# A change to a kernel

A Trainium2 kernel in raw Bass. Each change is traced through the code before it is run; then its result is given, and at the end why.

## The inputs

The reference program's inputs, by name, type and shape:

~~~text
x: float32 [512, 512]
src: int32 [16384]
dst: int32 [16384]
edge_type_4: int32 [16384]
edge_weight: float32 [16384]
L0_gnn_W: float32 [512, 512]
L0_gnn_b: float32 [512]
L0_gnn_diffusion_weights: float32 [4]
L1_gnn_W_self: float32 [512, 512]
L1_gnn_b_self: float32 [512]
L1_gnn_W_rel: float32 [4, 512, 512]
L1_gnn_b_rel: float32 [4, 512]
L1_gnn_ln1_g: float32 [512]
L1_gnn_ln1_b: float32 [512]
L1_gnn_ln2_g: float32 [512]
L1_gnn_ln2_b: float32 [512]
L1_gnn_W_ffn1: float32 [512, 1024]
L1_gnn_b_ffn1: float32 [1024]
L1_gnn_W_ffn2: float32 [1024, 512]
L1_gnn_b_ffn2: float32 [512]
L2_gnn_weight: float32 [512, 512]
L2_gnn_bias: float32 [512]
L3_gnn_Wl1: float32 [512, 512]
L3_gnn_bl1: float32 [512]
L3_gnn_Wr1: float32 [512, 512]
L3_gnn_Wl2: float32 [512, 512]
L3_gnn_bl2: float32 [512]
L3_gnn_Wr2: float32 [512, 512]
~~~

## The kernel

This version passes the check below. Parts that the changes do not touch are left out, as marked.

~~~python
from contextlib import ExitStack
import concourse.bass as bass
from concourse import mybir
F32 = mybir.dt.float32
F32R = mybir.dt.float32r
BF16 = mybir.dt.bfloat16
F16 = mybir.dt.float16
I32 = mybir.dt.int32
ALU = mybir.AluOpType
ACT = mybir.ActivationFunctionType
AX = mybir.AxisListType
PE, DVE = mybir.EngineType.PE, mybir.EngineType.DVE
P = 128
N = 512
D = 512
E = 16384
R = 4
NT = N // P
KT = D // P
CH = E // P
# ... lines 21 to 38 stand in the diff
    with ExitStack() as keep:
        def sem(name):
# ... lines 41 to 47 stand in the diff
        psum = [keep.enter_context(nc.psum_tensor(f"bank{i}", [P, 512], F32)) for i in range(8)]
        eye = sb("eye", [P, 2 * N - P], F32)
        eps = sb("eps", [P, 1], F32)
        slow_flag = sb("slow_flag", [P, 1], I32)
        def load_flag(engine, kind):
            return engine.to_reg(nc.values_load_multi_w_load_instructions(
                slow_flag[0:1, 0:1], [kind], min_val=0, max_val=1,
                skip_runtime_bounds_check_because="the chip writes 0 or 1")[1][0])
        build_matrices(nc, sem, wall, x, ident, ones, eye, eps, slow_flag, load_flag, psum, x_in, src_in, dst_in, typ_in,
                       wgt_in, w0_in, b0_in)
        run_blocks(nc, sem, wall, x, ident, ones, eye, eps, load_flag, psum, x_in, dw_in, wself_in, bself_in, wrel_in, brel_in,
                   g1_in, be1_in, g2_in, be2_in, wf1_in, bf1_in, wf2_in, bf2_in, w2_in, b2_in,
                   wl1_in, bl1_in, wr1_in, wl2_in, bl2_in, wr2_in, out)
def build_matrices(nc, sem, wall, x, ident, ones, eye, eps, slow_flag, load_flag, psum, x_in, src_in, dst_in, typ_in,
                   wgt_in, w0_in, b0_in):
    with ExitStack() as ctx:
# ... lines 64 to 76 stand in the diff
        viol = sb("viol", [P, 4], F32)
        first_chunk = sb("first_chunk", [P, NW], I32)
        stats = sb("stats0", [P, NT, 6], F32)
        mean_var = sb("mean_var0", [P, NT, 2], F32)
# ... lines 81 to 87 stand in the diff
        h = room[3][:, 0:NT * D].rearrange("p (t n) -> p t n", t=NT)
        taken = [0]
        def small(*shape):
            size = 1
            for n in shape:
                size *= n
            ap = room[1][:, taken[0]:taken[0] + size]
            taken[0] += size
            return ap.rearrange("p (a b) -> p a b", a=shape[0]) if len(shape) == 2 else ap
        e_int = small(3, P).bitcast(I32)
        e_wgt = small(P)
# ... lines 99 to 110 stand in the diff
        const_set, const_ready = sem("const_set"), sem("const_ready")
        iota_ready, eye_set = sem("iota_ready"), sem("eye_set")
        edges_ready, edges_t_ready = sem("edges_ready"), sem("edges_t_ready")
        cmp_ready, cmp_sum_ready, plan_ready = sem("cmp_ready"), sem("cmp_sum_ready"), sem("plan_ready")
# ... lines 115 to 126 stand in the diff
            return nc.values_load_multi_w_load_instructions(
                first_chunk[0:1, bass.ds(i * UNROLL, UNROLL)], [kind], min_val=0, max_val=CH - WC,
                skip_runtime_bounds_check_because="clamped to that on the chip")[1]
        block = ctx.enter_context(nc.Block())
        @block.sync
        def _(sp):
            sp.dma_start(e_int[:, 0, :], dst_in.rearrange(chunked, e=P)).then_inc(dst_loaded, 16)
            sp.wait_ge(next_set, 1)
            sp.dma_start(next_dst_i[0:CH - 1, :], dst_in.rearrange(chunked, e=P)[1:CH, 0:1],
                         allow_slow_non_contiguous=True).then_inc(next_loaded, 16)
            sp.dma_start(x[:], x_in.rearrange("(t p) f -> p t f", p=P)).then_inc(x_loaded, 16)
            sp.dma_start(w0, w0_in.rearrange("(k p) n -> p k n", p=P)).then_inc(w0_loaded, 16)
        @block.gpsimd
# ... lines 140 to 171 stand in the diff
            act.dma_start(e_int[:, 2, :], typ_in.rearrange(chunked, e=P)).then_inc(typ_loaded, 16)
            act.dma_start(e_wgt, wgt_in.rearrange(chunked, e=P)).then_inc(wgt_loaded, 16)
            act.wait_ge(const_ready, 4)
            for t in range(NT):
# ... lines 176 to 182 left out
            for t in range(NT):
                act.wait_ge(t_ready, t + 1)
                act.activation(h_t[:, :, t * P:(t + 1) * P], t_bank[t % 2][:].rearrange("p (k n) -> p k n", k=KT),
                               ACT.Copy).then_inc(t_out, 1)
            act.wait_ge(plan_ready, 2)
# ... lines 188 to 213 stand in the diff
            def link(ins):
                links[0] += 1
                ins.then_inc(chain_sem, 1)
                dve.wait_ge(chain_sem, links[0])
            dve.wait_ge(dst_loaded, 16)
            dve.tensor_copy(e_f32[:, 0, :], e_int[:, 0, :]).then_inc(edges_ready, 1)
            dve.wait_ge(src_loaded, 16)
            dve.tensor_copy(e_f32[:, 1, :], e_int[:, 1, :]).then_inc(edges_ready, 1)
            dve.wait_ge(typ_loaded, 16)
            dve.scalar_tensor_tensor(e_f32[:, 2, :], e_int[:, 2, :], float(N), e_int[:, 0, :], ALU.mult, ALU.add)\
                .then_inc(edges_ready, 1)
            dve.wait_ge(edges_ready, 1)
            dve.wait_ge(const_ready, 3)
            dve.tensor_scalar(chunk_cmp[:, 0, :], win_lo[:], e_f32[:, 0, P - 1:P], None, ALU.is_gt).then_inc(cmp_ready, 1)
            link(dve.tensor_scalar(span[:, 0, :], win_lo[:], float(WD), None, ALU.add))
            dve.tensor_scalar(chunk_cmp[:, 1, :], span[:, 0, :], e_f32[:, 0, 0:1], None, ALU.is_gt).then_inc(cmp_ready, 1)
            dve.wait_ge(next_loaded, 16)
            link(dve.tensor_copy(next_dst[:], next_dst_i[:]))
            dve.tensor_tensor(viol[:, 1:2], e_f32[:, 0, P - 1:P], next_dst[:], ALU.is_gt).then_inc(cmp_ready, 1)
            link(dve.tensor_tensor(disorder[:, 0:P - 1], e_f32[:, 0, 0:P - 1], e_f32[:, 0, 1:P], ALU.is_gt))
            dve.tensor_reduce(viol[:, 0:1], disorder[:, 0:P - 1], AX.X, ALU.add).then_inc(cmp_ready, 1)
            dve.wait_ge(x_loaded, 16)
            for t in range(NT):
                link(dve.bn_stats(stats[:, t, :], x[:, t, :]))
                dve.bn_aggr(mean_var[:, t, :], stats[:, t, :]).then_inc(var_ready, 1)
            dve.wait_ge(std_ready, NT)
            link(dve.reciprocal(rstd[:], std[:]))
# ... lines 241 to 249 stand in the diff
            link(dve.tensor_copy(part_b[:, 1, :], rest[:, 0, :]))
            link(dve.tensor_tensor(rest[:, 1, :], rest[:, 0, :], part_b[:, 1, :], ALU.subtract))
            link(dve.tensor_copy(part_b[:, 2, :], rest[:, 1, :]))
            link(dve.tensor_copy(parts[:].rearrange("p c v -> p v c"), part_b))
# ... lines 254 to 293 stand in the diff
                for m in range(NT):
# ... lines 295 to 306 stand in the diff
                dve.memset(slow_src, 0.0).then_inc(slow_free, 1)
                with dve.Fori(0, R) as r:
                    with dve.Fori(0, CH) as c:
# ... lines 310 to 327 stand in the diff
            pe.wait_ge(edges_ready, 2)
            pe.transpose(edge_bank[:, 0:P], e_f32[:, 1, :], ident[:]).then_inc(edges_t_ready, 1)
            pe.wait_ge(edges_ready, 3)
            pe.transpose(edge_bank[:, P:2 * P], e_f32[:, 2, :], ident[:]).then_inc(edges_t_ready, 1)
# ... lines 332 to 337 stand in the diff
                .then_inc(cmp_sum_ready, 1)
            for t in range(NT):
                pe.wait_ge(h_ready, t + 1)
                if t >= 2:
                    pe.wait_ge(t_out, t - 1)
                for k in range(KT):
                    ins = pe.transpose(t_bank[t % 2][:, k * P:(k + 1) * P], h[:, t, k * P:(k + 1) * P], ident[:])
                ins.then_inc(t_ready, 1)
            pe.wait_ge(w0_loaded, 16)
            for m in range(NT):
                pe.wait_ge(t_out, m + 1)
                for k in range(KT):
                    ins = pe.matmul(proj_bank[m][:], h_t[:, k, m * P:(m + 1) * P], w0[:, k, :],
                                    start=(k == 0), stop=(k == KT - 1))
                ins.then_inc(proj_ready, 1)
            pe.wait_ge(plan_ready, 2)
            slow = load_flag(pe, PE)
# ... lines 355 to 396 stand in the diff
                for t in range(NT):
                    pe.matmul(psum[NT + t][:], zeros[:, 0:P], zeros, start=True, stop=False)
                with pe.Fori(0, R) as r:
# ... lines 400 to 410 stand in the diff
                        ins = pe.matmul(psum[t][:], zeros[:, 0:P], zeros, start=False, stop=True)
                    ins.then_inc(slow_sum, 1)
                    pe.wait_ge(slow_out, r * NT + NT)
                for t in range(NT):
                    ins = pe.matmul(psum[NT + t][:], zeros[:, 0:P], zeros, start=False, stop=True)
                ins.then_inc(slow_cnt, 1)
# ... lines 417 to 422 left out
def run_blocks(nc, sem, wall, x, ident, ones, eye, eps, load_flag, psum, x_in, dw_in, wself_in, bself_in, wrel_in, brel_in,
               g1_in, be1_in, g2_in, be2_in, wf1_in, bf1_in, wf2_in, bf2_in, w2_in, b2_in,
               wl1_in, bl1_in, wr1_in, wl2_in, bl2_in, wr2_in, out):
    with ExitStack() as ctx:
        def sb(name, shape, dt):
            return ctx.enter_context(nc.sbuf_tensor(name, shape, dt))
        slots = sb("slots", [P, 8, KT * D], F32)
        def place(n, k=KT):
            return slots[:, n:n + k // KT, :].rearrange("p a (k n) -> p (a k) n", k=KT)
        wself, wrel = place(1), [place(2 + r) for r in range(R)]
        msg = [place(6), place(7), place(0), place(1)]
        wgt_sum = place(7)
        wf1 = slots[:, 2:4, :].rearrange("p a n -> p (a n)").rearrange("p (k n) -> p k n", k=KT)
        wf2 = place(4, GT)
        hid = place(6, GT)
        w2 = place(0)
# ... lines 439 to 446 stand in the diff
        hi = [sb(f"hi{i}", [P, NT, D], F32R) for i in range(2)]
        lo = [sb(f"lo{i}", [P, NT, D], F32R) for i in range(2)]
        cnt_r = sb("cnt_r", [P, NT, N], F32R)
        both_ways = sb("both_ways", [P, 2, N], F32)
        bias = sb("bias", [P, 6 + R, D], F32)
        bself, g1, be1, g2, be2, bf2 = (bias[:, i, :] for i in range(6))
        brel = [bias[:, 6 + r, :] for r in range(R)]
# ... lines 454 to 469 left out
        inv_cnt = sb("inv_cnt", [P, N], F32)
# ... lines 471 to 473 left out
        wrel_loaded = [sem(f"wrel{r}_loaded") for r in range(R)]
# ... lines 475 to 477 left out
        cnt_r_ready = sem("cnt_r_ready")
        wgt_add, self_biased, ffn_biased, ln2_biased = sem("wgt_add"), sem("self_biased"), sem("ffn_biased"), sem("ln2_biased")
# ... lines 480 to 502 left out
        main, t_bank, cnt_bank, misc_bank = psum[0:4], psum[4:6], psum[6], psum[7]
        hop_bank = [None, psum[0:4], psum[4:8], psum[0:4]]
# ... lines 505 to 510 left out
        def _(sp):
            sp.dma_start(dw[:], row(dw_in)).then_inc(dw_loaded, 16)
            sp.dma_start(wself, tiled(wself_in)).then_inc(wself_loaded, 16)
            for to, of in ((bself, bself_in), (g1, g1_in), (be1, be1_in), (g2, g2_in), (be2, be2_in), (bf2, bf2_in)):
                sp.dma_start(to, row(of)).then_inc(rows_loaded, 16)
            for r in range(R):
# ... lines 517 to 522 left out
            for r in range(R):
                sp.dma_start(wrel[r], tiled(wrel_in[r])).then_inc(wrel_loaded[r], 16)
            sp.wait_ge(msg_ready, R * NT)
# ... lines 526 to 538 left out
            sp.wait_ge(out_stored, 16 * NT)
        @block.gpsimd
        def _(pool):
            for t in range(NT):
# ... lines 543 to 553 stand in the diff
                pool.tensor_tensor(h[:, t, :], h[:, t, :], bself, ALU.add).then_inc(self_biased, 1)
                pool.wait_ge(h_ready[TO_REL], t + 1)
                pool.tensor_tensor(x[:, t, :], x[:, t, :], be2, ALU.add).then_inc(ln2_biased, 1)
            pool.wait_ge(msg_out, R * NT)
            for to, of in ((b2, b2_in), (bl1, bl1_in), (bl2, bl2_in)):
                pool.dma_start(to, row(of)).then_inc(late_rows_loaded, 16)
            for t in range(NT):
                pool.wait_ge(t_ready, use_of(H_FFN, t) + 1)
                pool.tensor_tensor(h[:, t, :], h[:, t, :], bf2, ALU.add).then_inc(ffn_biased, 1)
            pool.wait_ge(late_rows_loaded, 16 * 3)
            for t in range(NT):
                pool.wait_ge(h_ready[TO_GCN], t + 1)
                pool.tensor_tensor(x[:, t, :], x[:, t, :], b2, ALU.add).then_inc(gcn_biased, 1)
            for t in range(NT):
                pool.wait_ge(h_ready[TO_SAGE], t + 1)
                pool.wait_ge(split_hi[0], t + 1)
                pool.tensor_tensor(x[:, t, :], x[:, t, :], bl2, ALU.add).then_inc(sage_biased, 1)
        @block.scalar
        def _(act):
# ... lines 573 to 579 left out
            def empty(use, to):
                act.wait_ge(t_ready, use + 1)
                act.activation(to, t_bank[use % 2][:].rearrange("p (a n) -> p a n", n=to.shape[-1]) if len(to.shape) == 3
                               else t_bank[use % 2][:], ACT.Copy).then_inc(t_out, 1)
# ... lines 584 to 587 left out
            for m in range(NT):
                act.activation(hi[0][:, m, :], x[:, m, :], ACT.Copy).then_inc(hi_ready, 1)
            act.wait_ge(inv_row_ready, 1)
            for i in range(1, HOPS):
                for m in range(NT):
                    act.wait_ge(hop_ready, (i - 1) * NT + m + 1)
                    act.activation(hi[i % 2][:, m, :], hop_bank[i][m][:], ACT.Copy, scale=inv_row[:, m:m + 1])\
# ... lines 595 to 612 left out
            for g in range(GT):
                act.wait_ge(up_ready, g + 1)
                act.activation(hid[:, g, :], main[g % 4][:], ACT.Gelu, bias=bf1[:, g:g + 1]).then_inc(up_out, 1)
# ... lines 616 to 623 left out
            for m in range(NT):
                act.wait_ge(sup_ready, m + 1)
                act.activation(hi[0][:, m, :], main[m][:], ACT.Copy, scale=inv_root[:, m:m + 1]).then_inc(sup_hi, 1)
# ... lines 627 to 648 left out
        def _(dve):
            links = [0]
            def link(ins):
                links[0] += 1
                ins.then_inc(chain_sem, 1)
                dve.wait_ge(chain_sem, links[0])
# ... lines 655 to 670 left out
            for t in range(NT):
                dve.wait_ge(cnt_t_ready, t + 1)
                half = misc_bank if t % 2 else cnt_bank
# ... lines 674 to 683 left out
            for m in range(NT):
                dve.tensor_scalar(h[:, m, :], x[:, m, :], dw[:, 0:1], None, ALU.mult).then_inc(acc_ready, 1)
            for i in range(1, HOPS + 1):
                for m in range(NT):
                    rows = hop_bank[i][m]
                    if i < HOPS:
                        dve.wait_ge(hi_ready, i * NT + m + 1)
                        dve.scalar_tensor_tensor(lo[i % 2][:, m, :], rows[:], inv_row[:, m:m + 1],
                                                 hi[i % 2][:, m, :].bitcast(F32), ALU.mult, ALU.subtract).then_inc(lo_ready, 1)
# ... lines 693 to 706 left out
            for m in range(NT):
                dve.wait_ge(self_ready, m + 1)
                dve.wait_ge(self_biased, m + 1)
                dve.tensor_tensor(h[:, m, :], main[m][:], h[:, m, :], ALU.add).then_inc(self_out, 1)
# ... lines 711 to 713 left out
            dve.tensor_scalar(out_deg[:], out_deg[:], 1.0, None, ALU.add).then_inc(deg_ready, 1)
            dve.wait_ge(rel_rows_loaded, 16 * R)
            for r in range(R):
                for m in range(NT):
                    dve.wait_ge(msg_ready, r * NT + m + 1)
                    dve.tensor_tensor(msg[r][:, m, :], main[m][:], brel[r], ALU.add).then_inc(msg_out, 1)
# ... lines 720 to 730 left out
            for m in range(NT):
                dve.wait_ge(down_ready, m + 1)
                dve.wait_ge(ffn_biased, m + 1)
                dve.tensor_tensor(h[:, m, :], main[m][:], h[:, m, :], ALU.add).then_inc(down_out, 1)
# ... lines 735 to 740 left out
            def gcn_adjacency(t):
                dve.wait_ge(cnt_t_ready, NT + t + 1)
                half = misc_bank if t % 2 else cnt_bank
                dve.scalar_tensor_tensor(adj[:, t, :], half[:], 0.0, eye_of(t), ALU.is_gt, ALU.add).then_inc(cnt_t_out, 1)
            dve.wait_ge(inv_root_ready, 1)
            for half in range(2):
# ... lines 747 to 749 left out
                for m in pair:
                    dve.wait_ge(sup_hi, m + 1)
                    dve.scalar_tensor_tensor(lo[0][:, m, :], main[m][:], inv_root[:, m:m + 1], hi[0][:, m, :].bitcast(F32),
                                             ALU.mult, ALU.subtract).then_inc(sup_out, 1)
# ... lines 754 to 772 left out
            for layer in range(2):
                for k in range(KT):
                    dve.wait_ge(mean_ready[layer], k + 1)
                    dve.tensor_tensor(agg_t[layer][:, k, :], main[k][:], inv_cnt[:], ALU.mult).then_inc(mean_out[layer], 1)
                for m in range(NT):
                    dve.wait_ge(sage_ready[layer], m + 1)
                    if layer == 0:
                        dve.wait_ge(late_rows_loaded, 16 * 3)
                        dve.tensor_tensor(h[:, m, :], main[m][:], bl1, ALU.add).then_inc(sage_out[0], 1)
                        if m > 0:
                            split_rows(1, m - 1, relu_ready)
                    else:
                        dve.wait_ge(sage_biased, m + 1)
                        dve.tensor_tensor(x[:, m, :], main[m][:], x[:, m, :], ALU.add).then_inc(sage_out[1], 1)
# ... lines 787 to 789 left out
        def _(pe):
            slow = load_flag(pe, PE)
            def fill(use, blocks):
                if use >= 2:
                    pe.wait_ge(t_out, use - 1)
                for i, b in enumerate(blocks):
                    ins = pe.transpose(t_bank[use % 2][:, i * P:(i + 1) * P], b, ident[:])
                ins.then_inc(t_ready, 1)
            def fill_h(what, t, ready):
                pe.wait_ge(ready, t + 1)
                fill(use_of(what, t), [h[:, t, k * P:(k + 1) * P] for k in range(KT)])
            def fill_sage(what, q, k):
                pe.wait_ge(sage_loaded[q], 16)
                fill(use_of(what, k), [sage_raw[q][:, o, k * P:(k + 1) * P] for o in range(KT)])
            def transposed(what, t):
                pe.wait_ge(t_out, use_of(what, t) + 1)
            def product(bank, pairs, start=True, stop=True):
                for i, (left, right) in enumerate(pairs):
                    ins = pe.matmul(bank, left, right, start=start and i == 0, stop=stop and i == len(pairs) - 1)
                return ins
            def tile(t):
                return slice(t * P, (t + 1) * P)
            def rows_by(weight, m):
                return [(h_t[:, k, tile(m)], weight[:, k, :]) for k in range(KT)]
            def transpose_counts(base, tiles):
                for t in tiles:
                    n = base + t
# ... lines 817 to 819 left out
                    for s in range(NT):
                        ins = pe.transpose(bank[:, tile(s)], count[s][:, tile(t)], ident[:])
                    ins.then_inc(cnt_t_ready, 1)
# ... lines 823 to 845 left out
            pe.wait_ge(wgt_add, R - 1)
            pe.wait_ge(acc_ready, (HOPS - 1 + 1) * NT)
            for m in range(NT):
                ins = product(cnt_bank[:, m:m + 1], [(wgt_sum[:, s, tile(m)], ones[:, 0:1]) for s in range(NT)])
            ins.then_inc(wgt_deg_ready, 1)
            pe.wait_ge(wself_loaded, 16)
            fill_h(H_REL, 0, h_ready[TO_REL])
            for m in range(NT):
# ... lines 854 to 857 left out
                product(main[m][:], rows_by(wself, m)).then_inc(self_ready, 1)
            for r in range(R):
                pe.wait_ge(wrel_loaded[r], 16)
                for m in range(NT):
# ... lines 862 to 864 left out
                        pe.wait_ge(msg_out, (r - 1) * NT + m + 1)
                    product(main[m][:], rows_by(wrel[r], m)).then_inc(msg_ready, 1)
            for m in range(NT):
                for r in range(R):
# ... lines 869 to 875 stand in the diff
                    fill_h(H_FFN, m - 1, h_ready[MID])
            pe.wait_ge(wf1_loaded, 16)
            def up(g, nodes):
                return product(main[g % 4][:, nodes], [(wf1[:, k, tile(g)], h_t[:, k, nodes]) for k in range(KT)])
            transposed(H_FFN, NT - 2)
            for g in range(4):
                pe.wait_ge(agg_out, g + 1)
                up(g, slice(0, N - P))
# ... lines 884 to 886 left out
            for g in range(4):
                up(g, slice(N - P, N)).then_inc(up_ready, 1)
            for g in range(4, GT):
                pe.wait_ge(up_out, g - 3)
                up(g, slice(0, N)).then_inc(up_ready, 1)
            pe.wait_ge(wf2_loaded, 16)
            for m in range(NT):
                for g in range(GT):
# ... lines 895 to 898 left out
                    ins = pe.matmul(main[m][:], hid[:, g, tile(m)], wf2[:, g, :], start=(g == 0), stop=(g == GT - 1))
                ins.then_inc(down_ready, 1)
# ... lines 901 to 906 left out
            for m in range(NT):
                transposed(H_GCN, m)
                pe.wait_ge(down_out, m + 1)
                product(main[m][:], rows_by(w2, m)).then_inc(sup_ready, 1)
# ... lines 911 to 918 left out
            for m in range(NT):
                pairs = [(adj[:, s, tile(m)], part[0][:, s, :]) for part in (hi, lo) for s in range(NT)]
                product(main[m][:], pairs).then_inc(gcn_ready, 1)
# ... lines 922 to 924 left out
            product(cnt_bank[:], [(ones[:], count[s]) for s in range(NT)]).then_inc(cnt_ready, 1)
            def means(layer, exact):
                def rows_ready(s):
                    pe.wait_ge(split_ready[layer], s + 1)
                def pairs_of(k, s):
                    if exact:
                        return [(part[1 - layer][:, s, tile(k)], cnt_r[:, s, :]) for part in (hi, lo)]
                    return [(h[:, s, tile(k)], count[s])]
# ... lines 933 to 938 left out
                sums_over_nodes(main, pairs_of, rows_ready, mean_ready[layer], between)
            for layer in range(2):
                what = (H_SAGE1, H_SAGE2)[layer]
                if layer == 0:
# ... lines 943 to 945 left out
                    pe.wait_ge(cnt_r_ready, 1)
                else:
                    pe.wait_ge(sage_out[0], NT)
                with pe.If_eq(slow, 0):
                    means(layer, True)
                with pe.If_ne(slow, 0):
                    means(layer, False)
                wl, wr = 2 * layer, 2 * layer + 1
                for m in range(NT):
                    transposed(what, m)
                    pe.wait_ge(mean_out[layer], m + 1)
                    product(main[m][:], [(h_t[:, k, tile(m)], sage(wr, k)) for k in range(KT)], stop=False)
                    if m == 0:
                        pe.wait_ge(mean_out[layer], KT)
                    product(main[m][:], [(agg_t[layer][:, k, tile(m)], sage(wl, k)) for k in range(KT)], start=False)\
# ... lines 961 to 982 left out
~~~

## The check

Each version is built for the chip and then run in the instruction-level simulator with its race detector on. The run must end, and the outputs must be finite and agree with the reference within bounds. A version can fail by a data race, a semaphore race, a deadlock, NaN or inf, wrong values, a read of memory that it has not written, or a refusal by the build. The simulator fills memory that was never written with NaN and refuses most reads of bytes that still belong to an earlier tile.

## Change 1, to the kernel above

~~~diff
--- before.py
+++ after.py
@@ -21,18 +21,21 @@
 WD = 8
 NW = N // WD
 WC = 4
-V = 4
+V = 3
 WK = R * WD
+WM = V * WK + WD
 OUT_R = R + 1
 GROUP = 4
 UNROLL = 2 * GROUP
 RING = UNROLL
-HOT_WIN = CH // WC
+LEAD = CH // 4
+PACE = CH // NW
+HOT_WIN = (CH - LEAD) // PACE
 F1 = 2 * D
 GT = F1 // P
 EPS = 1e-5
 HOPS = 3
-assert N == D and V * WK == P and HOT_WIN % UNROLL == 0 and NW > HOT_WIN and E % P == 0
+assert N == D and WM <= P and HOT_WIN % UNROLL == 0 and NW > HOT_WIN and E % P == 0
 def gnn_program(nc, x_in, src_in, dst_in, typ_in, wgt_in, w0_in, b0_in, dw_in, wself_in, bself_in, wrel_in, brel_in,
                 g1_in, be1_in, g2_in, be2_in, wf1_in, bf1_in, wf2_in, bf2_in, w2_in, b2_in,
                 wl1_in, bl1_in, wr1_in, wl2_in, bl2_in, wr2_in, out):
@@ -41,7 +44,7 @@
             return keep.enter_context(nc.semaphore(name))
         def sb(name, shape, dt):
             return keep.enter_context(nc.sbuf_tensor(name, shape, dt))
-        wall = sb("wall", [P, NT, OUT_R, N], F32)
+        wall = sb("wall", [P, OUT_R, NT, N], F32)
         x = sb("x", [P, NT, D], F32)
         ident = sb("ident", [P, P], F32)
         ones = sb("ones", [P, P], F32)
@@ -64,13 +67,14 @@
         def sb(name, shape, dt):
             return ctx.enter_context(nc.sbuf_tensor(name, shape, dt))
         src_hot = sb("src_hot", [P, CH, N], BF16)
-        win = sb("win", [P, RING, WC, V, WK], BF16)
+        win = sb("win", [P, RING, WC, WM], BF16)
+        key_hot = sb("key_hot", [P, RING, WC, WK], BF16)
         z_sb = sb("z_sb", [P, GROUP, N], F32)
         key_iota = sb("key_iota", [P, R, N], F16)
         key_t = sb("key_t", [P, CH], F32)
         src_t = sb("src_t", [P, CH], F32)
-        parts = sb("parts", [P, CH, V - 1], F32)
-        fold = sb("fold", [P, OUT_R, WD], F32)
+        dst_t = sb("dst_t", [P, CH], F32)
+        parts = sb("parts", [P, CH, V], F32)
         win_lo = sb("win_lo", [P, NW], F32)
         next_dst_i = sb("next_dst_i", [P, 1], I32)
         next_dst = sb("next_dst", [P, 1], F32)
@@ -81,7 +85,8 @@
         std = sb("std0", [P, NT], F32)
         rstd = sb("rstd0", [P, NT], F32)
         shift = sb("shift0", [P, NT], F32)
-        room = [wall[:, t, :, :].rearrange("p r n -> p (r n)") for t in range(NT)]
+        whole = wall[:].rearrange("p r t n -> p (r t n)")
+        room = [whole[:, i * OUT_R * N:(i + 1) * OUT_R * N] for i in range(NT)]
         key_iota_i = room[0][:, 0:R * N].bitcast(I32)
         h_t = room[0][:, 0:KT * N].rearrange("p (k n) -> p k n", k=KT)
         w0 = room[2][:, 0:KT * D].rearrange("p (k n) -> p k n", k=KT)
@@ -99,12 +104,12 @@
         e_f32 = small(3, P)
         wgt_t = small(CH)
         rest = small(2, CH)
-        part_b = small(V - 1, CH // 2).bitcast(BF16)
+        part_b = small(V, CH // 2).bitcast(BF16)
         chunk_cmp = small(2, NW)
         disorder = small(P)
         span = small(3, NW)
         b0 = small(D)
-        slow_src, slow_key, zeros = src_hot[:, 0, :], src_hot[:, 1:1 + V, :], src_hot[:, 1 + V, :]
+        slow_src, slow_key, zeros = src_hot[:, 0, :], src_hot[:, 1:2 + V, :], src_hot[:, 2 + V, :]
         dst_loaded, src_loaded, typ_loaded, wgt_loaded = (sem(f"{n}_loaded") for n in ("dst", "src", "typ", "wgt"))
         x_loaded, w0_loaded, b0_loaded = sem("x_loaded"), sem("w0_loaded"), sem("b0_loaded")
         next_set, next_loaded = sem("next_set"), sem("next_loaded")
@@ -115,12 +120,14 @@
         chain_sem = sem("build_chain")
         var_ready, std_ready, shift_ready, h_ready = sem("var0_ready"), sem("std0_ready"), sem("shift0_ready"), sem("h0_ready")
         t_ready, t_out, proj_ready, proj_out = sem("h0_t_ready"), sem("h0_t_out"), sem("proj_ready"), sem("proj_out")
-        hot_ready, win_hot, win_ready = sem("hot_ready"), sem("win_hot"), sem("win_ready")
-        z_ready, z_copied, folded, side_free = sem("z_ready"), sem("z_copied"), sem("folded"), sem("side_free")
+        hot_ready, key_hot_ready, dst_hot_ready, win_ready = (
+            sem("hot_ready"), sem("key_hot_ready"), sem("dst_hot_ready"), sem("win_ready"))
+        z_ready, z_copied, z_t_ready, summed, counted = (
+            sem("z_ready"), sem("z_copied"), sem("z_t_ready"), sem("summed"), sem("counted"))
         slow_free, slow_ready, slow_sum, slow_out = sem("slow_free"), sem("slow_ready"), sem("slow_sum"), sem("slow_out")
         slow_cnt, slow_cnt_out, slow_zero = sem("slow_cnt"), sem("slow_cnt_out"), sem("slow_zero")
         z_bank = proj_bank = psum[0:4]
-        out_bank = [psum[4:6], psum[6:8]]
+        z_t_bank = psum[4:8]
         t_bank, edge_bank, cmp_bank = psum[4:6], psum[6], psum[7]
         chunked = "(c e) -> c e"
         def load_starts(kind, i):
@@ -140,32 +147,36 @@
         def _(pool):
             pool.memset(next_dst_i[:], N).then_inc(next_set, 1)
             pool.memset(ident[:], 0.0).then_inc(const_set, 1)
-            pool.memset(fold[:], 0.0).then_inc(const_set, 1)
             pool.memset(ones[:], 1.0).then_inc(const_ready, 1)
             pool.memset(eps[:], EPS).then_inc(const_ready, 1)
             pool.iota(win_lo[:], pattern=[[WD, NW]], base=0, channel_multiplier=0,
                       allow_small_or_imprecise_dtypes=True).then_inc(const_ready, 1)
-            pool.wait_ge(const_set, 2)
+            pool.wait_ge(const_set, 1)
             pool.affine_select(out=ident[:], in_=ident[:], compare_op=ALU.not_equal, fill=1.0, base=0,
                                pattern=[[-1, P]], channel_multiplier=1).then_inc(const_ready, 1)
             pool.iota(key_iota_i, pattern=[[1, R * N]], base=0, channel_multiplier=0).then_inc(iota_ready, 1)
             pool.wait_ge(iota_ready, 1)
             pool.tensor_copy(key_iota[:].rearrange("p r n -> p (r n)"), key_iota_i).then_inc(iota_ready, 1)
-            for v in range(V - 1):
-                last = pool.affine_select(out=fold[:, 0:R, :], in_=fold[:, 0:R, :], compare_op=ALU.not_equal, fill=1.0,
-                                          base=-WK * v, pattern=[[-WD, R], [-1, WD]], channel_multiplier=1)
-                last.then_inc(const_set, 1)
-                pool.wait_ge(const_set, 3 + v)
-            for r in range(R):
-                last = pool.affine_select(out=fold[:, R, :], in_=fold[:, R, :], compare_op=ALU.not_equal, fill=1.0,
-                                          base=-WK * (V - 1) - WD * r, pattern=[[-1, WD]], channel_multiplier=1)
-                last.then_inc(const_set, 1)
-                pool.wait_ge(const_set, 2 + V + r)
             pool.dma_start(b0, b0_in.partition_broadcast(P)).then_inc(b0_loaded, 16)
             pool.memset(eye[:], 0.0).then_inc(eye_set, 1)
             pool.wait_ge(eye_set, 1)
             pool.affine_select(out=eye[:], in_=eye[:], compare_op=ALU.not_equal, fill=1.0, base=N - P,
                                pattern=[[-1, 2 * N - P]], channel_multiplier=1).then_inc(eye_set, 1)
+            pool.wait_ge(plan_ready, 2)
+            slow = load_flag(pool, mybir.EngineType.Pool)
+            def weigh(i):
+                starts = load_starts(mybir.EngineType.Pool, i)
+                for j in range(UNROLL):
+                    pool.wait_ge(key_hot_ready, i * UNROLL + j + 1)
+                    pool.wait_ge(dst_hot_ready, i * UNROLL + j + 1)
+                    hot = key_hot[:, j, :, :].unsqueeze(2).broadcast_to([P, WC, V, WK])
+                    wgt = parts[:, bass.ds(starts[j], WC), :].unsqueeze(3).broadcast_to([P, WC, V, WK])
+                    pool.tensor_tensor(win[:, j, :, 0:V * WK].rearrange("p c (v k) -> p c v k", v=V), hot, wgt, ALU.mult)\
+                        .then_inc(win_ready, 1)
+            with pool.If_eq(slow, 0):
+                weigh(0)
+                with pool.Fori(1, NW // UNROLL) as i:
+                    weigh(i)
         @block.scalar
         def _(act):
             act.dma_start(e_int[:, 1, :], src_in.rearrange(chunked, e=P)).then_inc(src_loaded, 16)
@@ -188,26 +199,25 @@
             slow = load_flag(act, mybir.EngineType.Activation)
             def copy_group(first, i, side):
                 for k in range(GROUP):
-                    j = side * GROUP + k
-                    act.wait_ge(z_ready, i * UNROLL + j + 1)
+                    w = i * UNROLL + side * GROUP + k
+                    if not first:
+                        copy_counts(w - 2 * GROUP, k)
+                    act.wait_ge(z_ready, w + 1)
                     if not (first and side == 0):
-                        act.wait_ge(folded, i * UNROLL + j - GROUP + 1)
-                    act.activation(z_sb[:, k, :], z_bank[k][:], ACT.Copy).then_inc(z_copied, 1)
-                if not (first and side == 0):
-                    copy_out(i * UNROLL + (side - 1) * GROUP, 1 - side)
-            def copy_out(w0, side):
-                act.wait_ge(folded, w0 + GROUP)
-                for half in range(2):
-                    got = out_bank[side][half][:, 0:2 * OUT_R * GROUP * WD].rearrange("p (t r d) -> p t r d", t=2, r=OUT_R)
-                    act.activation(wall[:, 2 * half:2 * half + 2, :, bass.ds(w0 * WD, GROUP * WD)], got, ACT.Copy)\
-                        .then_inc(side_free, 1)
+                        act.wait_ge(z_t_ready, w - GROUP + 1)
+                    act.activation(z_sb[0:WM, k, :], z_bank[k][0:WM, :], ACT.Copy).then_inc(z_copied, 1)
+            def copy_counts(w, k):
+                act.wait_ge(summed, w + 1)
+                got = z_t_bank[k][:, NT * V * WK:NT * WM].rearrange("p (t d) -> p t d", t=NT)
+                act.activation(wall[:, R, :, bass.ds(w * WD, WD)], got, ACT.Copy).then_inc(counted, 1)
             with act.If_eq(slow, 0):
                 for side in range(2):
                     copy_group(True, 0, side)
                 with act.Fori(1, NW // UNROLL) as i:
                     for side in range(2):
                         copy_group(False, i, side)
-                copy_out(NW - GROUP, 1)
+                for w in range(NW - 2 * GROUP, NW):
+                    copy_counts(w, w % GROUP)
         @block.vector
         def _(dve):
             links = [0]
@@ -241,9 +251,10 @@
             for t in range(NT):
                 dve.tensor_scalar(shift[:, t:t + 1], mean_var[:, t, 0:1], rstd[:, t:t + 1], -1.0, ALU.mult, ALU.mult)\
                     .then_inc(shift_ready, 1)
-            dve.wait_ge(edges_t_ready, 3)
+            dve.wait_ge(edges_t_ready, 4)
             dve.tensor_copy(src_t[:], edge_bank[:, 0:P]).then_inc(edges_ready, 1)
             dve.tensor_copy(key_t[:], edge_bank[:, P:2 * P]).then_inc(edges_ready, 1)
+            dve.tensor_copy(dst_t[:], edge_bank[:, 3 * P:4 * P]).then_inc(edges_ready, 1)
             link(dve.tensor_copy(wgt_t, edge_bank[:, 2 * P:3 * P]))
             link(dve.tensor_copy(part_b[:, 0, :], wgt_t))
             link(dve.tensor_tensor(rest[:, 0, :], wgt_t, part_b[:, 0, :], ALU.subtract))
@@ -254,40 +265,49 @@
             dve.wait_ge(cmp_sum_ready, 1)
             link(dve.tensor_scalar(span[:, 0, :], cmp_bank[:, 0:NW], float(CH - WC), None, ALU.min))
             dve.tensor_copy(first_chunk[:], span[:, 0, :]).then_inc(plan_ready, 1)
+            link(dve.scalar_tensor_tensor(span[:, 2, :], win_lo[:], -float(PACE) / WD, span[:, 0, :], ALU.mult, ALU.add))
             link(dve.tensor_tensor(span[:, 1, :], cmp_bank[:, NW:2 * NW], span[:, 0, :], ALU.subtract))
-            link(dve.tensor_scalar(span[:, 2, :], span[:, 1, :], float(WC), None, ALU.is_gt))
+            link(dve.scalar_tensor_tensor(span[:, 2, :], span[:, 2, :], float(LEAD + PACE - 2 * WC), span[:, 1, :],
+                                          ALU.subtract, ALU.max))
+            link(dve.tensor_scalar(span[:, 2, :], span[:, 2, :], float(WC), None, ALU.is_gt))
             link(dve.tensor_reduce(viol[:, 2:3], span[:, 2, :], AX.X, ALU.add))
-            dve.tensor_copy(viol[:, 3:4], cmp_bank[:, 2 * NW:2 * NW + 1]).then_inc(side_free, 1)
-            dve.wait_ge(side_free, 1)
+            link(dve.tensor_copy(viol[:, 3:4], cmp_bank[:, 2 * NW:2 * NW + 1]))
             link(dve.tensor_tensor(span[:, 1, 0:1], viol[:, 2:3], viol[:, 3:4], ALU.add))
             dve.tensor_scalar(slow_flag[:], span[:, 1, 0:1], 0.0, None, ALU.is_gt).then_inc(plan_ready, 1)
             dve.wait_ge(plan_ready, 2)
             slow = load_flag(dve, DVE)
             dve.wait_ge(iota_ready, 2)
-            dve.wait_ge(edges_ready, 5)
+            dve.wait_ge(edges_ready, 6)
+            def source_hot(n):
+                dve.tensor_scalar(src_hot[:, bass.ds(n, 1), :].squeeze(1), key_iota[:, 0, :], src_t[:, bass.ds(n, 1)], None,
+                                  ALU.is_equal).then_inc(hot_ready, 1)
             def windows(first, i, side, starts, with_hots):
-                mine = range(side * GROUP, (side + 1) * GROUP)
-                for j in mine:
+                for j in range(side * GROUP, (side + 1) * GROUP):
+                    w = i * UNROLL + j
                     if with_hots:
-                        for c in range(WC):
-                            n = (i * UNROLL + j) * WC + c
-                            dve.tensor_scalar(src_hot[:, bass.ds(n, 1), :].squeeze(1), key_iota[:, 0, :],
-                                              src_t[:, bass.ds(n, 1)], None, ALU.is_equal).then_inc(hot_ready, 1)
+                        for c in range(PACE):
+                            source_hot(w * PACE + LEAD + c)
                     if not first:
-                        dve.wait_ge(z_ready, i * UNROLL + j - RING + 1)
-                    key = key_t[:, bass.ds(starts[j], WC)].unsqueeze(2).unsqueeze(3).broadcast_to([P, WC, R, WD])
-                    want = key_iota[:, :, bass.ds((i * UNROLL + j) * WD, WD)].unsqueeze(1).broadcast_to([P, WC, R, WD])
-                    dve.tensor_tensor(win[:, j, :, V - 1, :].rearrange("p c (r d) -> p c r d", r=R),
-                                      key, want, ALU.is_equal).then_inc(win_hot, 1)
-                for j in mine:
-                    dve.wait_ge(win_hot, i * UNROLL + j + 1)
-                    hot = win[:, j, :, V - 1, :].unsqueeze(2).broadcast_to([P, WC, V - 1, WK])
-                    wgt = parts[:, bass.ds(starts[j], WC), :].unsqueeze(3).broadcast_to([P, WC, V - 1, WK])
-                    dve.tensor_tensor(win[:, j, :, 0:V - 1, :], hot, wgt, ALU.mult).then_inc(win_ready, 1)
-            def pass_of_windows(first, i, with_hots):
+                        dve.wait_ge(z_ready, w - RING + 1)
+                    here = bass.ds(starts[j], WC)
+                    key = key_t[:, here].unsqueeze(2).unsqueeze(3).broadcast_to([P, WC, R, WD])
+                    want = key_iota[:, :, bass.ds(w * WD, WD)].unsqueeze(1).broadcast_to([P, WC, R, WD])
+                    dve.tensor_tensor(key_hot[:, j, :, :].rearrange("p c (r d) -> p c r d", r=R), key, want, ALU.is_equal)\
+                        .then_inc(key_hot_ready, 1)
+                    dst = dst_t[:, here].unsqueeze(2).broadcast_to([P, WC, WD])
+                    want = key_iota[:, 0, bass.ds(w * WD, WD)].unsqueeze(1).broadcast_to([P, WC, WD])
+                    dve.tensor_tensor(win[:, j, :, V * WK:WM], dst, want, ALU.is_equal).then_inc(dst_hot_ready, 1)
+            def sum_parts(w0):
+                for k in range(GROUP):
+                    dve.wait_ge(z_t_ready, w0 + k + 1)
+                    got = z_t_bank[k][:, 0:NT * V * WK].rearrange("p (v r d) -> p r d v", v=V, d=WD)
+                    dve.tensor_reduce(wall[:, 0:R, :, bass.ds((w0 + k) * WD, WD)].rearrange("p r t d -> p (r t) d"),
+                                      got, AX.X, ALU.add).then_inc(summed, 1)
+            def pass_of_windows(i, with_hots):
                 starts = load_starts(DVE, i)
                 for side in range(2):
-                    windows(first, i, side, starts, with_hots)
+                    sum_parts(i * UNROLL + (side - 3) * GROUP)
+                    windows(False, i, side, starts, with_hots)
             def projection():
                 dve.wait_ge(b0_loaded, 16)
                 dve.wait_ge(h_ready, NT)
@@ -295,12 +315,22 @@
                     dve.wait_ge(proj_ready, m + 1)
                     dve.tensor_tensor(x[:, m, :], proj_bank[m][:], b0, ALU.add).then_inc(proj_out, 1)
             with dve.If_eq(slow, 0):
-                pass_of_windows(True, 0, True)
+                for c in range(LEAD):
+                    source_hot(c)
+                starts = load_starts(DVE, 0)
+                for side in range(2):
+                    windows(True, 0, side, starts, True)
                 projection()
-                with dve.Fori(1, HOT_WIN // UNROLL) as i:
-                    pass_of_windows(False, i, True)
+                starts = load_starts(DVE, 1)
+                windows(False, 1, 0, starts, True)
+                sum_parts(0)
+                windows(False, 1, 1, starts, True)
+                with dve.Fori(2, HOT_WIN // UNROLL) as i:
+                    pass_of_windows(i, True)
                 with dve.Fori(HOT_WIN // UNROLL, NW // UNROLL) as i:
-                    pass_of_windows(False, i, False)
+                    pass_of_windows(i, False)
+                for w0 in range(NW - 3 * GROUP, NW, GROUP):
+                    sum_parts(w0)
             with dve.If_ne(slow, 0):
                 projection()
                 dve.memset(zeros, 0.0).then_inc(slow_zero, 1)
@@ -310,18 +340,18 @@
                         dve.wait_ge(slow_free, r * CH + c + 1)
                         dve.tensor_scalar(slow_src, key_iota[:, 0, :], src_t[:, bass.ds(c, 1)], None, ALU.is_equal)\
                             .then_inc(slow_ready, 1)
-                        for v in range(V - 1):
+                        for v in range(V):
                             dve.tensor_scalar(slow_key[:, v, :], key_iota[:, bass.ds(r, 1), :].squeeze(1),
                                               key_t[:, bass.ds(c, 1)], parts[:, bass.ds(c, 1), v], ALU.is_equal, ALU.mult)\
                                 .then_inc(slow_ready, 1)
-                        dve.tensor_scalar(slow_key[:, V - 1, :], key_iota[:, bass.ds(r, 1), :].squeeze(1),
+                        dve.tensor_scalar(slow_key[:, V, :], key_iota[:, bass.ds(r, 1), :].squeeze(1),
                                           key_t[:, bass.ds(c, 1)], None, ALU.is_equal).then_inc(slow_ready, 1)
                     dve.wait_ge(slow_sum, r + 1)
                     for t in range(NT):
-                        dve.tensor_copy(wall[:, t, bass.ds(r, 1), :].squeeze(1), psum[t][:]).then_inc(slow_out, 1)
+                        dve.tensor_copy(wall[:, bass.ds(r, 1), t, :].squeeze(1), psum[t][:]).then_inc(slow_out, 1)
                 dve.wait_ge(slow_cnt, 1)
                 for t in range(NT):
-                    dve.tensor_copy(wall[:, t, R, :], psum[NT + t][:]).then_inc(slow_cnt_out, 1)
+                    dve.tensor_copy(wall[:, R, t, :], psum[NT + t][:]).then_inc(slow_cnt_out, 1)
         @block.tensor
         def _(pe):
             pe.wait_ge(const_ready, 4)
@@ -332,6 +362,7 @@
             pe.wait_ge(wgt_loaded, 16)
             pe.transpose(edge_bank[:, 2 * P:3 * P], e_wgt, ident[:]).then_inc(edges_t_ready, 1)
             pe.wait_ge(cmp_ready, 4)
+            pe.transpose(edge_bank[:, 3 * P:4 * P], e_f32[:, 0, :], ident[:]).then_inc(edges_t_ready, 1)
             pe.matmul(cmp_bank[:, 0:2 * NW], ones[:], chunk_cmp.rearrange("p a w -> p (a w)"), start=True, stop=True)
             pe.matmul(cmp_bank[:, 2 * NW:2 * NW + 1], ones[:], viol[:, 0:1], start=False, stop=False, skip_group_check=True)
             pe.matmul(cmp_bank[:, 2 * NW:2 * NW + 1], ones[:], viol[:, 1:2], start=False, stop=True, skip_group_check=True)\
@@ -355,42 +386,42 @@
             def sum_group(first, i, side, starts, with_hots):
                 for k in range(GROUP):
                     j = side * GROUP + k
-                    pe.wait_ge(win_ready, i * UNROLL + j + 1)
+                    w = i * UNROLL + j
+                    pe.wait_ge(win_ready, w + 1)
                     if with_hots:
-                        pe.wait_ge(hot_ready, (i * UNROLL + j + 1) * WC)
+                        pe.wait_ge(hot_ready, w * PACE + LEAD + PACE)
                     if first and side == 0:
                         pe.wait_ge(proj_out, k + 1)
                     else:
-                        pe.wait_ge(z_copied, i * UNROLL + j - GROUP + 1)
+                        pe.wait_ge(z_copied, w - GROUP + 1)
                     for c in range(WC):
-                        ins = pe.matmul(z_bank[k][:], win[:, j, c, :, :].rearrange("p v k -> p (v k)"),
+                        ins = pe.matmul(z_bank[k][0:WM, :], win[:, j, c, :],
                                         src_hot[:, bass.ds(starts[j] + c, 1), :].squeeze(1), start=(c == 0), stop=(c == WC - 1))
                     ins.then_inc(z_ready, 1)
-            def fold_group(first, w0, side, freed):
-                if not first:
-                    pe.wait_ge(side_free, freed)
+            def transpose_group(first, w0):
                 for k in range(GROUP):
                     pe.wait_ge(z_copied, w0 + k + 1)
+                    if not first:
+                        pe.wait_ge(counted, w0 + k - GROUP + 1)
+                    blocks = z_t_bank[k][:, 0:NT * WM].rearrange("p (b t d) -> p b t d", t=NT, d=WD)
                     for t in range(NT):
-                        col = (t % 2) * OUT_R * GROUP * WD
-                        to = out_bank[side][t // 2][:, col:col + OUT_R * GROUP * WD]
-                        to = to.rearrange("p (r w d) -> p r w d", r=OUT_R, w=GROUP)
-                        ins = pe.matmul(to[:, :, k, :], z_sb[:, k, t * P:(t + 1) * P], fold[:], start=True, stop=True)
-                    ins.then_inc(folded, 1)
-            def pass_of_windows(first, i, with_hots):
+                        ins = pe.transpose(blocks[:, :, t, :], z_sb[0:WM, k, t * P:(t + 1) * P], ident[0:WM, 0:WM])
+                    ins.then_inc(z_t_ready, 1)
+            def pass_of_windows(i, with_hots):
                 starts = load_starts(PE, i)
                 for side in range(2):
-                    sum_group(first, i, side, starts, with_hots)
-                    if not (first and side == 0):
-                        fold_group(first, i * UNROLL + (side - 1) * GROUP, 1 - side, 1 + (2 * i + side - 2) * 2)
+                    sum_group(False, i, side, starts, with_hots)
+                    transpose_group(False, i * UNROLL + (side - 1) * GROUP)
             with pe.If_eq(slow, 0):
-                pe.wait_ge(const_set, 2 + V - 1 + R)
-                pass_of_windows(True, 0, True)
+                starts = load_starts(PE, 0)
+                sum_group(True, 0, 0, starts, True)
+                sum_group(True, 0, 1, starts, True)
+                transpose_group(True, 0)
                 with pe.Fori(1, HOT_WIN // UNROLL) as i:
-                    pass_of_windows(False, i, True)
+                    pass_of_windows(i, True)
                 with pe.Fori(HOT_WIN // UNROLL, NW // UNROLL) as i:
-                    pass_of_windows(False, i, False)
-                fold_group(False, NW - GROUP, 1, 1 + 2 * (NW // GROUP - 2))
+                    pass_of_windows(i, False)
+                transpose_group(False, NW - GROUP)
             with pe.If_ne(slow, 0):
                 pe.wait_ge(proj_out, NT)
                 pe.wait_ge(slow_zero, 1)
@@ -400,11 +431,11 @@
                     for t in range(NT):
                         pe.matmul(psum[t][:], zeros[:, 0:P], zeros, start=True, stop=False)
                     with pe.Fori(0, CH) as c:
-                        pe.wait_ge(slow_ready, (r * CH + c + 1) * (V + 1))
+                        pe.wait_ge(slow_ready, (r * CH + c + 1) * (V + 2))
                         for t in range(NT):
-                            for v in range(V - 1):
+                            for v in range(V):
                                 pe.matmul(psum[t][:], slow_src[:, t * P:(t + 1) * P], slow_key[:, v, :], start=False, stop=False)
-                            ins = pe.matmul(psum[NT + t][:], slow_src[:, t * P:(t + 1) * P], slow_key[:, V - 1, :],
+                            ins = pe.matmul(psum[NT + t][:], slow_src[:, t * P:(t + 1) * P], slow_key[:, V, :],
                                             start=False, stop=False)
                         ins.then_inc(slow_free, 1)
                     for t in range(NT):
@@ -439,8 +470,8 @@
         sage_raw = [place(1), place(2), place(3), place(4)]
         agg_t = [place(6), place(7)]
         def sage(q, k):
-            return wall[:, k, q, :]
-        count = [wall[:, t, R, :] for t in range(NT)]
+            return wall[:, q, k, :]
+        count = [wall[:, R, t, :] for t in range(NT)]
         h = sb("h", [P, NT, D], F32)
         h_t = sb("h_t", [P, KT, N], F32)
         adj = sb("adj", [P, NT, N], F32R)
@@ -543,11 +574,11 @@
                 pool.wait_ge(hi_ready, t + 1)
                 pool.tensor_tensor(lo[0][:, t, :], x[:, t, :], hi[0][:, t, :].bitcast(F32), ALU.subtract)\
                     .then_inc(lo_ready, 1)
-            pool.tensor_tensor(wgt_sum, wall[:, :, 0, :], wall[:, :, 1, :], ALU.add).then_inc(wgt_add, 1)
+            pool.tensor_tensor(wgt_sum, wall[:, 0, :, :], wall[:, 1, :, :], ALU.add).then_inc(wgt_add, 1)
             for r in range(2, R):
                 pool.wait_ge(wgt_add, r - 1)
-                pool.tensor_tensor(wgt_sum, wgt_sum, wall[:, :, r, :], ALU.add).then_inc(wgt_add, 1)
-            pool.tensor_copy(cnt_r[:], wall[:, :, R, :]).then_inc(cnt_r_ready, 1)
+                pool.tensor_tensor(wgt_sum, wgt_sum, wall[:, r, :, :], ALU.add).then_inc(wgt_add, 1)
+            pool.tensor_copy(cnt_r[:], wall[:, R, :, :]).then_inc(cnt_r_ready, 1)
             pool.wait_ge(rows_loaded, 16 * 6)
             for t in range(NT):
                 pool.wait_ge(t_ready, use_of(H_REL, t) + 1)
@@ -869,7 +900,7 @@
                     for s in range(NT):
                         if m == 0:
                             pe.wait_ge(msg_out, max(r * NT + s, (R - 1) * NT) + 1)
-                        ins = pe.matmul(main[m][:], wall[:, s, r, tile(m)], msg[r][:, s, :],
+                        ins = pe.matmul(main[m][:], wall[:, r, s, tile(m)], msg[r][:, s, :],
                                         start=(r == 0 and s == 0), stop=(r == R - 1 and s == NT - 1))
                 ins.then_inc(agg_ready, 1)
                 if m > 0:
~~~

### Trace

1. The diff, in order.
   - Constants: V=3, WK=32, WM=3·32+8=104, LEAD=32, PACE=2, HOT_WIN=(128−32)/2=48.
   - `wall` becomes [P, OUT_R, NT, N]; `room` is cut from the flat view.
   - SBUF: `win` shrinks, `key_hot` and `dst_t` are new, `fold` goes. `slow_key` and `zeros` are reindexed.
   - Semaphores: `key_hot_ready`, `dst_hot_ready`, `z_t_ready`, `summed`, `counted` are new; `win_hot`, `folded`, `side_free` go. `z_t_bank` is psum[4:8].
   - GpSimd: `fold` building goes, the weight product `weigh` arrives.
   - ScalarE: `copy_counts` replaces `copy_out`.
   - VectorE: `dst_t`, a new slow test, `source_hot`, `windows`, `sum_parts`, a new order.
   - TensorE: a fourth edge transpose, `transpose_group` instead of `fold_group`.
   - `run_blocks`: wall indices swapped.

2. Constants and space. 104 ≤ 128, 48 % 8 = 0 and 64 > 48, so the assertion holds. SBUF bytes per partition: src_hot 131072, wall 40960, x 8192, ident and ones 1024, eye 3584, win 6656, key_hot 2048, z_sb 8192, key_iota 4096, three [P,CH] tensors 1536, parts 1536, win_lo 256, first_chunk 256, and about 210 of small items. The sum is about 209620. The Trainium skill gives about 208 KiB usable, 212992, so some 3.3 KB remain. The growth is 2048+512−1536−160 = 864. It fits.

3. Rooms. The flat `wall` is still 10240 elements, and each room keeps 2560. Room 1's listed pieces are 384+128+384+128+256+192+128+128+192+512 = 2432; part_b keeps 3·64 under `small(V, CH // 2)`. No growth there.

4. Constants on GpSimd. `const_set` is now incremented once before `pool.wait_ge(const_set, 1)`, by the ident memset. TensorE's old wait on `const_set` is removed with `fold`. This closes.

5. Edge bank. Does the fourth transpose meet a VectorE read of psum[6]? VectorE waits `edges_t_ready, 4` before any edge read. The transpose needs `cmp_ready, 4`, whose four increments VectorE issues earlier. No cycle. `edges_ready` totals 3+3=6, matching the wait.

6. Slow test. span2 = start − 2w, then (span2 − 26) max span1, then > 4. A fast run therefore has start ≤ 2w+30, so the last chunk is ≤ 2w+33. TensorE waits `w * PACE + LEAD + PACE` = 2w+34 hots. At w=0, 32+2=34 were issued; at w=47, 128. Later windows need no wait since all 128 were awaited. The `link` calls order each span rewrite. Exact.

7. Window data. VectorE writes `key_hot[:, j]` and `win[:, j, :, 96:104]`; GpSimd waits on both counts, then writes `win[..., 0:96]` and increments `win_ready`. TensorE reads all 104 columns after `win_ready`, and the VectorE part is covered through GpSimd's wait on `dst_hot_ready`. Slot reuse: window 8 waits `z_ready` 1, meaning the matmuls of window 0 ended, hence GpSimd's read of key_hot slot 0 too. `parts` is written through `link` before `plan_ready` reaches 2, which GpSimd awaits; `first_chunk` likewise. All GpSimd operands are SBUF, so the ban on PSUM is respected.

8. Layout. The transpose of z_sb[0:104] lands at column b·32+t·8+d, with b=v·4+r. `sum_parts` reads v·128+(r·4+t)·8+d, the same number. The 416 columns fit one bank. Counts have b=12, columns 384 to 415, as `copy_counts` slices. In `wall`, r steps 4·N and t steps N, so `(r t)` merges. The result is [P,16,8] from [P,16,8,3], reduced on v. Each transpose overwrites with fp32, and the Trainium skill says clearing bits leaves other data in place, so four in one bank keep their values.

9. Start-up by hand. VectorE issues 32 hots, windows 0–7 without waits on z, then projection. TensorE sums 0–3 after proj_out 1..4 and 4–7 after z_copied 1..4, then transposes 0–3 with no `counted` wait. ScalarE copies 0–3 freely, and 4–7 after z_t_ready 1..4. VectorE windows 8–11 need z_ready 1..4, then `sum_parts(0)` needs z_t_ready 1..4. No cycle.

10. Trip i=1. ScalarE at w=8: `copy_counts(0)` waits summed 1, then z_ready 9 and z_t_ready 5. TensorE sums 8–11 with z_copied 5..8, already given, then transposes 4 with counted 1, given. Does ScalarE stall on w=9 against transpose 5? Transpose 5 needs counted 2, ScalarE needs summed 2 for it, and VectorE has done that without ScalarE. It advances one window at a time.

11. Middle and last. In group G VectorE sums G−3, which TensorE transposes after summing G−2, whose windows and hots were issued earlier; then windows G need z_ready of G−2. Last: VectorE's loop ends with group 12 summed, then sums 52..63. TensorE ends with group 15, needing counted 57..60; ScalarE's tail `copy_counts` 56..63 supplies them after summed. Complete.

12. PSUM banks. z_t_bank[k] is written by TensorE, read by VectorE, then by ScalarE after `summed`, and rewritten only after `counted`. z_bank reuse waits `z_copied`; z_sb reuse waits `z_t_ready`. The first transposes into psum[4:8] follow VectorE's edge and compare reads through `plan_ready` and ScalarE's reads through `t_out`. Nothing overlaps.

13. Wall over live scratch. `sum_parts(0)` overwrites room 1's b0 and room 2's w0. Its z_t_ready wait follows TensorE's projection and all four proj_out. ScalarE writes relation R over part of `h`, whose transposes also ended. Ordered.

14. Slow path. slow_src is 0, slow_key 1–4, zeros 5. Increments per chunk are 1+3+1=5, equal to V+2. The wall stores are swapped to (r, t).

15. `run_blocks`. `sage`, `count`, `wgt_sum`, `cnt_r` and the aggregation all swap to (relation, tile). Use of `wall` inside left-out lines cannot be judged.

16. Legality. Is `pe.transpose` into a [P,13,8] strided output accepted? The element count is 104 and the partitions 128; the old fold matmul used a similar strided output. The Trainium skill does not forbid it for 4-byte data. VectorE loads one more set of eight starts (four in all), a mild register cost.

17. Forecast. No certain fault was found. The riskiest new access is TensorE's rewrite of `z_t_bank` behind two readers, closed by `pe.wait_ge(counted, w0 + k - GROUP + 1)`. A builder refusal of the transpose shape or of the registers is the remaining doubt. The version should pass.

Verdict before the run: it passes the check (chance of passing: 80 in 100).

### Result

The version passed the check.

## Why change 1 passed

A near version failed with a data race:

~~~text
PsumBankConflict: PSUM bank conflict (core 0): Activation READ(bank4) and the earlier DVE READ(bank4) both use PSUM bank 4, partitions 0-31, and nothing orders them: the earlier instruction is DVE instruction #128 and engine Activation is only synchronized with DVE instructions through #111.
Prior Instruction I-789 : DVE TensorReduce wait:S[z_t_ready]>=1 out=[dt.float32@wall_set:[[10240, 128], [2560, 4], [512, 4], [1, 8]]] in=[dt.float32@bank4_set:[[512, 128], [104, 4], [1, 32], [32, 3]]] op=AluOpType.add axis=AxisListType.X  update:S[summed]++1
[cut]
~~~

From that version to this one (the hunks that bear on the fault; 6 others are left out):

~~~diff
--- before.py
+++ after.py
@@ -200,14 +201,14 @@
                 for k in range(GROUP):
                     w = i * UNROLL + side * GROUP + k
+                    if not first:
+                        copy_counts(w - 2 * GROUP, k)
                     act.wait_ge(z_ready, w + 1)
                     if not (first and side == 0):
                         act.wait_ge(z_t_ready, w - GROUP + 1)
                     act.activation(z_sb[0:WM, k, :], z_bank[k][0:WM, :], ACT.Copy).then_inc(z_copied, 1)
-                    if not (first and side == 0):
-                        copy_counts(w - GROUP, k)
             def copy_counts(w, k):
-                act.wait_ge(z_t_ready, w + 1)
-                got = z_t_bank[k][:, 0:NT * WM].rearrange("p (t m) -> p t m", t=NT)[:, :, V * WK:WM]
-                act.activation(wall[:, :, R, bass.ds(w * WD, WD)], got, ACT.Copy).then_inc(counted, 1)
+                act.wait_ge(summed, w + 1)
+                got = z_t_bank[k][:, NT * V * WK:NT * WM].rearrange("p (t d) -> p t d", t=NT)
+                act.activation(wall[:, R, :, bass.ds(w * WD, WD)], got, ACT.Copy).then_inc(counted, 1)
             with act.If_eq(slow, 0):
                 for side in range(2):
@@ -216,6 +217,6 @@
                     for side in range(2):
                         copy_group(False, i, side)
-                for k in range(GROUP):
-                    copy_counts(NW - GROUP + k, k)
+                for w in range(NW - 2 * GROUP, NW):
+                    copy_counts(w, w % GROUP)
         @block.vector
         def _(dve):
@@ -300,7 +301,7 @@
                 for k in range(GROUP):
                     dve.wait_ge(z_t_ready, w0 + k + 1)
-                    got = z_t_bank[k][:, 0:NT * WM].rearrange("p (t m) -> p t m", t=NT)[:, :, 0:V * WK]
-                    dve.tensor_reduce(wall[:, :, 0:R, bass.ds((w0 + k) * WD, WD)],
-                                      got.rearrange("p t (v r d) -> p t r d v", v=V, r=R), AX.X, ALU.add).then_inc(summed, 1)
+                    got = z_t_bank[k][:, 0:NT * V * WK].rearrange("p (v r d) -> p r d v", v=V, d=WD)
+                    dve.tensor_reduce(wall[:, 0:R, :, bass.ds((w0 + k) * WD, WD)].rearrange("p r t d -> p (r t) d"),
+                                      got, AX.X, ALU.add).then_inc(summed, 1)
             def pass_of_windows(i, with_hots):
                 starts = load_starts(DVE, i)
@@ -402,9 +403,8 @@
                     pe.wait_ge(z_copied, w0 + k + 1)
                     if not first:
-                        pe.wait_ge(summed, w0 + k - GROUP + 1)
                         pe.wait_ge(counted, w0 + k - GROUP + 1)
+                    blocks = z_t_bank[k][:, 0:NT * WM].rearrange("p (b t d) -> p b t d", t=NT, d=WD)
                     for t in range(NT):
-                        ins = pe.transpose(z_t_bank[k][:, t * WM:(t + 1) * WM], z_sb[0:WM, k, t * P:(t + 1) * P],
-                                           ident[0:WM, 0:WM])
+                        ins = pe.transpose(blocks[:, :, t, :], z_sb[0:WM, k, t * P:(t + 1) * P], ident[0:WM, 0:WM])
                     ins.then_inc(z_t_ready, 1)
             def pass_of_windows(i, with_hots):
~~~

The easiest place to break was the shared bank `z_t_bank[k]`. After one transpose group, VectorE reads its weight columns and ScalarE reads its count columns. The columns are disjoint, but the bank is the same.

The line that orders the two readers is `act.wait_ge(summed, w + 1)` in `copy_counts`. `summed` is incremented by the VectorE `tensor_reduce` itself, so ScalarE starts after that read has completed. TensorE's `pe.wait_ge(counted, w0 + k - GROUP + 1)` then covers both readers, since `counted` follows `summed`.

The near version had `act.wait_ge(z_t_ready, w + 1)` there, the same semaphore on which `sum_parts` waits. Its message reports Activation READ(bank4) against a DVE TensorReduce with `wait:S[z_t_ready]>=1`, nothing ordering them. The Activation instruction's own text is cut; it is likely the first `copy_counts`.

The rule comes from the message, and the Trainium skill's page on PSUM agrees: reads by two engines on one bank and quadrant collide, disjoint columns included. The swapped `wall` axes and the new column order do not supply this ordering.

On a chip. No chip run of this version is shown, and a pass in the simulator leaves that open.

The trace in hindsight. The forecast was right. Step 12 decided it: "read by VectorE, then by ScalarE after `summed`, and rewritten only after `counted`". 

Recounted and holding: 864 bytes of growth, 2w+34 hots, 416 columns, VectorE's last sums 52..63, counted 57..60, four sets of starts on VectorE.

Step 17 named TensorE's rewrite as riskiest, while the near run failed on the two reads; step 12 had closed that pair too.

The result settles step 16's doubts about the strided transpose output and the registers, as far as the build and simulator go. Step 15 left unseen uses of `wall` open, and the run shows no fault there.

To carry over. When a change gives two engines separate columns of one PSUM bank, check that the second reader waits on the first reader's completion and not only on the producer's semaphore. Then check that the rewrite waits on the last reader.
